# A change to a kernel

A Trainium2 kernel in raw Bass. Each change is traced through the code before it is run; then its result is given, and at the end why.

## The inputs

From the reference program:

~~~python
kernel_name = 'mk_macaron_d1_jaxref_r8_6c8691'
~~~

The reference program's inputs, by name, type and shape:

~~~text
L0_attn_x: float32 [2, 1024, 128]
L0_attn_Wq: float32 [128, 128]
L0_attn_Wk: float32 [128, 128]
L0_attn_Wv: float32 [128, 128]
L0_attn_Wo: float32 [128, 128]
L0_ffn_Wqkv: float32 [6, 128, 3072]
L0_ffn_q_scale: float32 [6, 64]
L0_ffn_k_scale: float32 [6, 64]
L0_ffn_Wo: float32 [6, 1024, 128]
L0_ffn_ln_g: float32 [6, 128]
L0_ffn_ln_b: float32 [6, 128]
L0_ffn_W1: float32 [6, 128, 682]
L0_ffn_b1: float32 [6, 682]
L0_ffn_W2: float32 [6, 341, 128]
L0_ffn_b2: float32 [6, 128]
~~~

## The kernel

This version passes the check below. Parts that the changes do not touch are left out, as marked.

~~~python
from contextlib import ExitStack
import numpy as np
import concourse.bass as bass
from concourse import mybir
FP32 = mybir.dt.float32
BF16 = mybir.dt.bfloat16
INT32 = mybir.dt.int32
ALU = mybir.AluOpType
ACT = mybir.ActivationFunctionType
AX_X = mybir.AxisListType.X
P = 128
BATCH, SEQ, DIM = 2, 1024, 128
DEPTH, HEADS, DHEAD = 6, 16, 64
WINDOW = 32
INNER = HEADS * DHEAD
FF = int(DIM * 4 * 2 / 3)
FFB = [P, P, FF - 2 * P]
TILES = BATCH * SEQ // P
PAIRS = TILES // 2
TPB = SEQ // P
PADDED = WINDOW + SEQ
KEYS = 64 + WINDOW
QUAD = 4 * KEYS
BODIES = DEPTH * PAIRS
# ... lines 25 to 48 stand in the diff
def known(eng, value):
    return value if isinstance(value, int) else eng.snap(value)
def pair_column(n):
    p = n % PAIRS
    return p * (2 * P) + p // (PAIRS // 2) * WINDOW + WINDOW
# ... lines 54 to 60 left out
def spread(ap, shape):
    return ap.unsqueeze(2).broadcast_to(shape)
class Rsqrt:
# ... lines 64 to 67 left out
    def step(self):
        e, k = self.eng, self.k
        if k:
            e.wait_ge(self.done, self.count + k)
        if k == 0:
            i = e.tensor_scalar(self.xc, self.x, 1e-24, None, ALU.max)
        elif k == 1:
            i = e.tensor_scalar(self.y.bitcast(INT32), self.xc.bitcast(INT32), -0.5, RSQRT_MAGIC, ALU.mult, ALU.add)
        elif k % 3 == 2:
            i = e.scalar_tensor_tensor(self.a, self.y, -0.5, self.y, ALU.mult, ALU.mult)
        elif k % 3 == 0:
            i = e.tensor_tensor(self.b, self.a, self.xc, ALU.mult)
        else:
            i = e.scalar_tensor_tensor(self.y, self.b, 1.5, self.y, ALU.add, ALU.mult)
        i.then_inc(self.done, 1)
        self.k += 1
    def rest(self):
        while self.k < STEPS:
            self.step()
def layernorm_to_columns(nc, base, xT, ident, psum, name):
    with ExitStack() as ctx:
        sb = lambda n, s: ctx.enter_context(nc.sbuf_tensor(f"{name}_{n}", s, FP32))
        sem = lambda n: ctx.enter_context(nc.semaphore(f"{name}_{n}"))
        centred, square = sb("centred", [P, TILES, DIM]), sb("square", [P, TILES, DIM])
        mean, var, varc = sb("mean", [P, TILES]), sb("var", [P, TILES]), sb("varc", [P, TILES])
        rstd, ta, tb = sb("rstd", [P, TILES]), sb("ta", [P, TILES]), sb("tb", [P, TILES])
        stats, newton, normed, turned, evacuated = (sem(x) for x in ("stats", "newton", "normed", "turned", "evacuated"))
        block = ctx.enter_context(nc.Block())
        @block.vector
        def _(dve):
            full = [P, TILES, DIM]
# ... lines 99 to 126 left out
def add_half_of_columns(nc, base, xT, ident, psum, name):
    with ExitStack() as ctx:
        sem = lambda n: ctx.enter_context(nc.semaphore(f"{name}_{n}"))
# ... lines 130 to 144 left out
def stack(nc, dram, const, xT, psum, name):
# ... lines 146 to 148 left out
    with ctx:
        def sb(n, shape, dt=FP32):
            return ctx.enter_context(nc.sbuf_tensor(f"{name}_{n}", shape, dt))
        def sem(n):
            return ctx.enter_context(nc.semaphore(f"{name}_{n}"))
        w_qkv = sb("w_qkv", [P, 3 * INNER])
        w_o = sb("w_o", [P, INNER // P, DIM])
        w_1 = sb("w_1", [P, 2 * FF])
        w_2 = sb("w_2", [P, 3, DIM])
        ffn_cols = sb("ffn_cols", [P, 9])
        qk_scales = sb("qk_scales", [P, 4 * DHEAD])
        x1T = sb("x1T", [P, BATCH * PADDED])
# ... lines 161 to 170 stand in the diff
        qT = sb("qT", [P, 8, P])
        kT = sb("kT", [P, 2, 8, 2, WINDOW + P])
        v_tok = sb("v_tok", [P, 2, INNER])
        v_win = sb("v_win", [KEYS, 2, 2, INNER])
        top = sb("top", [P, HEADS])
        shifted = sb("shifted", [P, 4, QUAD])
        probs = sb("probs", [P, 4, QUAD])
        total, rtotal = sb("total", [P, HEADS]), sb("rtotal", [P, HEADS])
        probs_n = sb("probs_n", [P, 4, QUAD])
        pT = sb("pT", [KEYS, 4, 4 * P])
        oT = sb("oT", [P, 8, 2 * P])
# ... lines 182 to 188 stand in the diff
        xnT = sb("xnT", [P, 2 * P])
        up = sb("up", [P, 3, 2 * P])
        gate = sb("gate", [P, 3, 2 * P])
        hidden = sb("hidden", [P, 3, 2 * P])
        y2 = sb("y2", [P, 2 * P])
        proj_full, s_full, tr_full = sem("proj_full"), sem("s_full"), sem("tr_full")
        tr_evac, v_evac, squared, exp_done = sem("tr_evac"), sem("v_evac"), sem("squared"), sem("exp_done")
        zeroed = sem("zeroed")
# ... lines 197 to 219 stand in the diff
                sp.dma_start(w_1[:], dram["W1"][bass.ds(l, 1), :, :].rearrange("o p n -> p (o n)")).then_inc(ffn_loaded, 16)
                sp.dma_start(w_2[:, 0:2, :], dram["W2"][bass.ds(l, 1), 0:2 * P, :].rearrange("o (j p) n -> p (o j) n", p=P)).then_inc(ffn_loaded, 16)
                sp.dma_start(w_2[0:FFB[2], 2, :], dram["W2"][bass.ds(l, 1), 2 * P:FF, :].rearrange("o p n -> p (o n)")).then_inc(ffn_loaded, 16)
                sp.dma_start(ffn_cols[:], dram["ffn_cols"][bass.ds(l, 1), :, :].rearrange("o p n -> p (o n)")).then_inc(ffn_loaded, 16)
            def move_v(n, s):
                wait(sp, v_evac, 2 * (2 * n + s) + 2)
                now, before = v_tok[:, s, :], v_tok[:, 1 - s, :]
# ... lines 227 to 252 left out
            with sp.Fori(1, DEPTH - 1) as l:
                layer(l, False, False)
            layer(DEPTH - 1, False, True)
        @block.tensor
        def _(pe):
            def project(i, c):
# ... lines 259 to 270 stand in the diff
            def scores(n, s, q):
                i = 2 * n + s
                wait(pe, s_sub, 4 * i + q - 1)
                if q == 0:
                    pe.wait_ge(tr_evac, job(n, "AB"[s] + "KT0") + 1)
                    wait(pe, kprev_done, i)
# ... lines 277 to 286 left out
                last.then_inc(s_full, 1)
            def tenant(n, name):
                wait(pe, tr_evac, job(n, name) - 2)
                return psum[:, bank_of(n, name), :]
# ... lines 291 to 332 stand in the diff
                last.then_inc(tr_full, 1)
            def ffn_columns(n):
                bank = tenant(n, "B*XN")
                pe.wait_ge(xn_done, n)
                for t in range(2):
                    last = nc.tensor.transpose(bank[:, t * P:(t + 1) * P], xn_tok[:, t, :], ident[:])
                last.then_inc(tr_full, 1)
            def ffn_up(n, j):
                bank = tenant(n, f"B*H{j}")
                if j == 0:
                    pe.wait_ge(tr_evac, job(n, "B*XN") + 1)
                    pe.wait_ge(ffn_loaded, (n - 1) // PAIRS * 64 + 64)
                m = FFB[j]
                nc.tensor.matmul(bank[0:m, 0:2 * P], w_1[:, j * P:j * P + m], xnT[:], start=True, stop=True, skip_group_check=True)
                nc.tensor.matmul(bank[0:m, 2 * P:4 * P], w_1[:, FF + j * P:FF + j * P + m], xnT[:],
                                 start=True, stop=True, skip_group_check=True).then_inc(tr_full, 1)
            def ffn_down(n):
                bank = tenant(n, "B*FO")
                pe.wait_ge(hidden_done, 3 * n)
                for j, m in enumerate(FFB):
                    last = nc.tensor.matmul(bank[:, 0:2 * P], w_2[0:m, j, :], hidden[0:m, j, :], start=(j == 0), stop=(j == 2))
                last.then_inc(tr_full, 1)
            def turn(n):
                first = isinstance(n, int) and n == 0
# ... lines 357 to 404 stand in the diff
                ffn_up(BODIES, j)
            ffn_down(BODIES)
        @block.scalar
        def _(act):
            def evac(n, name):
                act.wait_ge(tr_full, job(n, name) + 1)
                return psum[:, bank_of(n, name), :]
            def evac_q(n, s, half):
                bank = evac(n, "AB"[s] + f"QT{half}")
                wait(act, s_full, 4 * (2 * n + s))
                nc.scalar.activation(qT[:, 4 * half:4 * half + 4, :], bank.rearrange("p (j t) -> p j t", j=4),
                                     ACT.Copy).then_inc(tr_evac, 1)
            def evac_k(n, s, half):
                bank = evac(n, "AB"[s] + f"KT{half}").rearrange("p (j t) -> p j t", j=4)
                act.wait_ge(zeroed, 2)
                for h2 in range(2):
                    r = slice(64 * h2, 64 * h2 + 64)
# ... lines 422 to 452 stand in the diff
                act.wait_ge(ffn_loaded, (n - 1) // PAIRS * 64 + 64)
                nc.scalar.activation(xnT[:], bank[:, 0:2 * P], ACT.Identity, bias=ffn_cols[:, 1:2], scale=ffn_cols[:, 0:1]).then_inc(tr_evac, 1)
            def evac_up(n, j):
                m = FFB[j]
                bank = evac(n, f"B*H{j}")
                wait(act, hidden_done, 3 * (n - 1))
                nc.scalar.activation(gate[0:m, j, :], bank[0:m, 2 * P:4 * P], ACT.Gelu, bias=ffn_cols[0:m, 5 + j:6 + j])
                nc.scalar.activation(up[0:m, j, :], bank[0:m, 0:2 * P], ACT.Identity, bias=ffn_cols[0:m, 2 + j:3 + j]).then_inc(tr_evac, 1)
            def evac_down(n):
                bank = evac(n, "B*FO")
                wait(act, x2_done, n - 1)
                nc.scalar.activation(y2[:], bank[:, 0:2 * P], ACT.Identity, bias=ffn_cols[:, 8:9]).then_inc(tr_evac, 1)
            def turn(n):
                first = isinstance(n, int) and n == 0
# ... lines 467 to 505 stand in the diff
                evac_up(BODIES, j)
            evac_down(BODIES)
        @block.vector
        def _(dve):
# ... lines 510 to 513 left out
            def top_of(n, s, q):
                dve.wait_ge(s_full, 4 * (2 * n + s) + q + 1)
                dve.tensor_reduce(top[:, 4 * q:4 * q + 4], heads4(s_bank(q)), AX_X, ALU.max).then_inc(max_done, 1)
            def subtract_top(n, s, q):
                i = 2 * n + s
                dve.wait_ge(max_done, 4 * i + q + 1)
# ... lines 520 to 534 stand in the diff
                if c == 0:
                    dve.wait_ge(tables_done, i + 1)
                wait(dve, qk_normed, 4 * (i - 1) + c + 1)
                straight_c = straight[:, c, :].rearrange("p (h d) -> p h d", d=DHEAD)
                crossed_c = crossed[:, c, :].rearrange("p (h d) -> p h d", d=DHEAD)
                hd = DHEAD // 2
                dve.tensor_tensor(straight_c, bank, cos.unsqueeze(1).broadcast_to([P, 8, DHEAD]), ALU.mult)
                for lo, hi in ((0, hd), (hd, 0)):
                    x = dve.tensor_tensor(crossed_c[:, :, lo:lo + hd], bank[:, :, hi:hi + hd],
                                          sin[:, lo:lo + hd].unsqueeze(1).broadcast_to([P, 8, hd]), ALU.mult)
                x.then_inc(rotary_done, 1)
                wait(dve, newton, STEPS * i)
                dve.tensor_reduce(norm2[:, 8 * c:8 * c + 8], squares[:, c, :].rearrange("p (h d) -> p h d", d=DHEAD),
                                  AX_X, ALU.add).then_inc(norm2_done, 1)
# ... lines 549 to 555 stand in the diff
                dve.tensor_scalar(kT[:, 1 - s, :, :, 0:WINDOW].rearrange("p j h t -> p (j h) t"),
# ... lines 557 to 584 stand in the diff
                dve.tensor_tensor(hidden[0:m, j, :], up[0:m, j, :], gate[0:m, j, :], ALU.mult).then_inc(hidden_done, 1)
            def ffn_residual(n):
                c = pair_column(n - 1)
                dve.wait_ge(tr_evac, job(n, "B*FO") + 1)
                dve.tensor_tensor(xT[:, bass.ds(c, 2 * P)], y2[:], x1T[:, bass.ds(c, 2 * P)], ALU.add).then_inc(x2_done, 1)
            def turn(n):
                first = isinstance(n, int) and n == 0
# ... lines 592 to 636 stand in the diff
            dve.memset(norm2[:], 1.0).then_inc(zeroed, 1)
            dve.memset(x1T[:], 0.0).then_inc(zeroed, 1)
            dve.wait_ge(zeroed, 4)
            shift(0, 0)
# ... lines 641 to 653 stand in the diff
        @block.gpsimd
        def _(pool):
            def fold(i, n, s):
                pool.wait_ge(scales_loaded, i // TILES * 16 + 16)
                wait(pool, norm2_done, 4 * (i - 1))
                at = (n % (TPB // 2) * 2 + s) * (4 * DHEAD)
                pool.tensor_tensor(turn_tables[:, s, :], tables[:, bass.ds(at, 4 * DHEAD)], qk_scales[:], ALU.mult).then_inc(tables_done, 1)
            def normalise(n, s, q):
# ... lines 662 to 668 stand in the diff
                pool.wait_ge(rotary_done, 4 * i + c + 1)
                pool.tensor_tensor(straight[:, c, :], straight[:, c, :], crossed[:, c, :], ALU.add).then_inc(qk_added, 1)
            def scale(i, c, turned):
                if c == 0:
                    pool.wait_ge(newton, STEPS * i + STEPS)
                    pool.wait_ge(qk_added, 4 * i + 4)
                wait(pool, tr_full, turned)
                pool.tensor_tensor(qk[:, c, :].rearrange("p (h d) -> p h d", d=DHEAD),
                                   straight[:, c, :].rearrange("p (h d) -> p h d", d=DHEAD),
                                   spread(rnorm[:, 8 * c:8 * c + 8], [P, 8, DHEAD]), ALU.mult).then_inc(qk_normed, 1)
            def turn(n):
                last = isinstance(n, int) and n == BODIES - 1
                for s in range(2):
                    more = not (last and s == 1)
# ... lines 683 to 695 stand in the diff
            for c in range(4):
                scale(0, c, 0)
            over_turns(pool, turn)
def window_attention(nc, dram, const, base, xT, psum):
    ident, ident16, masks = const["ident"], const["ident16"], const["masks"]
    HD = DIM // HEADS
    BLOCKS = 2 * TILES
    ctx = ExitStack()
    with ctx:
        def sb(n, shape, dt=FP32):
            return ctx.enter_context(nc.sbuf_tensor(f"wa_{n}", shape, dt))
        def sem(n):
            return ctx.enter_context(nc.semaphore(f"wa_{n}"))
# ... lines 709 to 712 left out
        v_win = sb("v_win", [KEYS, BLOCKS, DIM])
# ... lines 714 to 723 left out
        oT = sb("oT", [P, P])
        loaded, kv_full, kv_evac, q_spread = sem("loaded"), sem("kv_full"), sem("kv_evac"), sem("q_spread")
        s_full, max_done, s_sub, exp_done = sem("s_full"), sem("max_done"), sem("s_sub"), sem("exp_done")
        sum_done, rec_done, probs_normed = sem("sum_done"), sem("rec_done"), sem("probs_normed")
# ... lines 728 to 739 left out
        def _(pe):
# ... lines 741 to 766 left out
            def turn_probs(t, q):
                wait(pe, p_evac, 4 * t + q - 1)
                pe.wait_ge(probs_normed, 4 * t + q + 1)
                for h in range(4):
                    last = nc.tensor.transpose(psum[0:KEYS, 2 + q % 2, h * P:(h + 1) * P], probs_n[:, q, h * KEYS:(h + 1) * KEYS], ident[:])
                last.then_inc(p_turned, 1)
# ... lines 773 to 801 left out
        def _(act):
# ... lines 803 to 812 left out
            def exps(t, q):
                act.wait_ge(s_sub, 4 * t + q + 1)
                wait(act, probs_normed, 4 * (t - 1) + q + 1)
                nc.scalar.activation(probs[:, q, :], shifted[:, q, :], ACT.Exp).then_inc(exp_done, 1)
            def evac_p(t, q):
                act.wait_ge(p_turned, 4 * t + q + 1)
                nc.scalar.activation(pT[:, q, :], psum[0:KEYS, 2 + q % 2, :], ACT.Copy).then_inc(p_evac, 1)
# ... lines 820 to 836 left out
        def _(dve):
# ... lines 838 to 845 left out
            def sums(t, q):
                dve.wait_ge(exp_done, 4 * t + q + 1)
                dve.tensor_reduce(total[:, 4 * q:4 * q + 4], heads4(probs[:, q, :]), AX_X, ALU.add).then_inc(sum_done, 1)
                dve.wait_ge(sum_done, 4 * t + q + 1)
                wait(dve, probs_normed, 4 * (t - 1) + q + 1)
                dve.reciprocal(rtotal[:, 4 * q:4 * q + 4], total[:, 4 * q:4 * q + 4]).then_inc(rec_done, 1)
# ... lines 852 to 867 left out
        def _(pool):
# ... lines 869 to 876 left out
            def normalise(t, q):
                pool.wait_ge(rec_done, 4 * t + q + 1)
                wait(pool, p_turned, 4 * (t - 1) + q + 1)
                pool.tensor_tensor(heads4(probs_n[:, q, :]), heads4(probs[:, q, :]),
                                   spread(rtotal[:, 4 * q:4 * q + 4], [P, 4, KEYS]), ALU.mult).then_inc(probs_normed, 1)
# ... lines 882 to 895 left out
def macaron(nc, dram, out):
    ctx = ExitStack()
    with ctx:
        def sb(n, shape, dt=FP32):
            return ctx.enter_context(nc.sbuf_tensor(n, shape, dt))
# ... lines 901 to 907 left out
        psum = ctx.enter_context(nc.psum_tensor("psum", [P, 8, 512], FP32))
# ... lines 909 to 937 left out
def rotary_constants():
    f = np.float32
    half = np.arange(0, DHEAD, 2, dtype=f)
# ... lines 941 to 960 left out
def kernel(L0_attn_x, L0_attn_Wq, L0_attn_Wk, L0_attn_Wv, L0_attn_Wo, L0_ffn_Wqkv, L0_ffn_q_scale,
# ... lines 962 to 973 left out
    for part in range(2):
# ... lines 975 to 988 left out
    dram = {n: nc.dram_tensor(f"in_{n}", v.shape, mybir.dt.from_np(v.dtype), kind="ExternalInput").ap() for n, v in arrays.items()}
# ... lines 990 to 993 left out
~~~

## The check

Each version is built for the chip and then run in the instruction-level simulator with its race detector on. The run must end, and the outputs must be finite and agree with the reference within bounds. A version can fail by a data race, a semaphore race, a deadlock, NaN or inf, wrong values, a read of memory that it has not written, or a refusal by the build. The simulator fills memory that was never written with NaN and refuses most reads of bytes that still belong to an earlier tile. The race detector takes semaphore waits and drains, with what follows from them, as order. Queue order serves between TensorE's matmuls and transposes, except in the row-tile case below; on another engine it does not order a compute instruction's write after an earlier compute instruction's read, whatever the distance. It also counts as data races, when nothing orders them, two engines on one PSUM bank and 32-partition quadrant, reads included; two matmuls from different row tiles of one tiling mode into one bank and quadrant; and two Pool instructions in which different Q7 cores both read or both write the same 16 partitions, the cores being counted from each operand's start partition. A wait on an engine's compute instruction covers its earlier compute instructions. Most reads of SBUF or PSUM bytes last written under another tensor's name are refused, padding included.

## Change 1, to the kernel above

~~~diff
--- before.py
+++ after.py
@@ -25,24 +25,27 @@
 MASKED = -1.0e30
 RSQRT_MAGIC = float(0x5F3759DF)
 STEPS = 11
-CHUNKS = ["v0", "v1", "q0", "k0", "q1", "k1"]
-TURN_A = ["QT0", "KT0", "QT1", "KT1", "*XT", "PT0", "PT1", "OT0", "PT2", "PT3", "OT1"]
-TURN_B = ["QT0", "KT0", "QT1", "KT1", "*XN", "*H0", "*H1", "*H2", "PT0", "PT1", "OT0", "PT2", "PT3",
-          "OT1", "*FO", "WO"]
+CHUNKS = ["q0", "k0", "q1", "k1", "v0", "v1"]
+TURN_A = ["QT0", "KT0", "QT1", "KT1", "*PT0", "*PT1", "*PT2", "*OT0", "*PT3", "*OT1", "*WO"]
+TURN_B = ["QT0", "KT0", "QT1", "KT1", "*XT", "PT0", "PT1", "PT2", "OT0", "*XN", "PT3", "*H0", "*H1", "*H2",
+          "OT1", "*FO"]
 TURN = ["A" + x for x in TURN_A] + ["B" + x for x in TURN_B]
 FIRST_TURN = [x for x in TURN if "*" not in x]
+REST = ["A*PT0", "A*PT1", "A*PT2", "A*OT0", "A*PT3", "A*OT1", "A*WO", "B*XT", "B*XN", "B*H0", "B*H1", "B*H2", "B*FO"]
 SKIPPED = len(TURN) - len(FIRST_TURN)
 def job(n, name):
     if isinstance(n, int) and n == 0:
         return FIRST_TURN.index(name)
     if isinstance(n, int) and n == BODIES:
-        return len(TURN) * BODIES - SKIPPED + ["A*XT", "B*XN", "B*H0", "B*H1", "B*H2", "B*FO"].index(name)
+        return len(TURN) * BODIES - SKIPPED + REST.index(name)
     return n * len(TURN) + (TURN.index(name) - SKIPPED)
 def bank_of(n, name):
     if isinstance(n, int):
         return 5 + job(n, name) % 3
     return 5 + (TURN.index(name) - SKIPPED) % 3
-assert len(TURN) % 3 == 0 and SKIPPED % 3 == 0
+assert len(TURN) % 3 == 0
+def of_tile_before(s, name):
+    return "B" + name if s else "A*" + name
 def wait(eng, sem, value):
     if not (isinstance(value, int) and value <= 0):
         eng.wait_ge(sem, value)
@@ -161,10 +164,10 @@
         xs = sb("xs", [P, 2, P])
         turn_tables = sb("turn_tables", [P, 2, 4 * DHEAD])
         squares = sb("squares", [P, 4, 512])
-        norm2 = sb("norm2", [P, 2 * HEADS + 2])
-        norm2c = sb("norm2c", [P, 2 * HEADS + 2])
-        rnorm = sb("rnorm", [P, 2 * HEADS + 2])
-        na, nb = sb("na", [P, 2 * HEADS + 2]), sb("nb", [P, 2 * HEADS + 2])
+        norm2 = sb("norm2", [P, 2 * HEADS])
+        norm2c = sb("norm2c", [P, 2 * HEADS])
+        rnorm = sb("rnorm", [P, 2 * HEADS])
+        na, nb = sb("na", [P, 2 * HEADS]), sb("nb", [P, 2 * HEADS])
         straight = sb("straight", [P, 4, 512])
         crossed = sb("crossed", [P, 4, 512])
         qk = sb("qk", [P, 4, 512])
@@ -182,7 +185,7 @@
         y1 = sb("y1", [P, 2 * P])
         xs2 = sb("xs2", [P, 2 * P])
         x_tok = sb("x_tok", [P, 2, P])
-        lmean = sb("lmean", [P, 2])
+        lmean, lvar, lvarc, rstd, la, lb = (sb(x, [P, 2]) for x in ("lmean", "lvar", "lvarc", "rstd", "la", "lb"))
         xc_tok = sb("xc_tok", [P, 2, P])
         lsq = sb("lsq", [P, 2, P])
         xn_tok = sb("xn_tok", [P, 2, P])
@@ -197,23 +200,25 @@
         xs_done, max_done, s_sub, sum_done, rec_done = (sem(x) for x in ("xs_done", "max_done", "s_sub", "sum_done", "rec_done"))
         rotary_done, norm2_done, newton = sem("rotary_done"), sem("norm2_done"), sem("newton")
         kprev_done, x1_done, xs2_done, ln_done, xn_done = (sem(x) for x in ("kprev_done", "x1_done", "xs2_done", "ln_done", "xn_done"))
-        hidden_done, x2_done = sem("hidden_done"), sem("x2_done")
+        hidden_done, x2_done, ln_newton = sem("hidden_done"), sem("x2_done"), sem("ln_newton")
         tables_done, probs_normed, qk_added, qk_normed = (sem(x) for x in ("tables_done", "probs_normed", "qk_added", "qk_normed"))
-        qkv_loaded, scales_loaded, wo_loaded, ffn_loaded, v_moved = (sem(x) for x in ("qkv_loaded", "scales_loaded", "wo_loaded", "ffn_loaded", "v_moved"))
+        loaded = {x: sem(x + "_loaded") for x in "qkv"}
+        scales_loaded, wo_loaded, ffn_loaded, v_moved = (sem(x) for x in ("scales_loaded", "wo_loaded", "ffn_loaded", "v_moved"))
         block = ctx.enter_context(nc.Block())
         def s_bank(q):
             return psum[:, 3 + q % 2, 0:QUAD]
         @block.sync
         def _(sp):
             def load_qkv(l):
-                folded, l = known(sp, TILES * l), known(sp, l)
-                wait(sp, proj_full, known(sp, 6 * TILES * l))
-                sp.dma_start(w_qkv[:], dram["Wqkv"][bass.ds(l, 1), :, :].rearrange("o p n -> p (o n)")).then_inc(qkv_loaded, 16)
-                wait(sp, tables_done, folded)
+                for part, chunks_done in enumerate((3, 4, 6)):
+                    at = slice(part * INNER, (part + 1) * INNER)
+                    wait(sp, proj_full, known(sp, 6 * TILES * l - 6 + chunks_done) if not isinstance(l, int) or l else 0)
+                    sp.dma_start(w_qkv[:, at], dram["Wqkv"][bass.ds(l, 1), :, at].rearrange("o p n -> p (o n)")).then_inc(loaded["qkv"[part]], 16)
+                wait(sp, tables_done, TILES * l)
                 sp.dma_start(qk_scales[:], dram["qk_scales"][bass.ds(l, 1), :, :].rearrange("o p n -> p (o n)")).then_inc(scales_loaded, 16)
             def load_wo(l):
                 if not (isinstance(l, int) and l == 0):
-                    wait(sp, tr_full, known(sp, job(PAIRS * l - 1, "BWO") + 1))
+                    wait(sp, tr_full, known(sp, job(PAIRS * l, "A*WO") + 1))
                 sp.dma_start(w_o[:], dram["Wo"][bass.ds(l, 1), :, :].rearrange("o (j p) n -> p (o j) n", p=P)).then_inc(wo_loaded, 16)
             def load_ffn(l):
                 wait(sp, x2_done, known(sp, PAIRS * l))
@@ -259,12 +264,14 @@
                 if c == 0:
                     pe.wait_ge(xs_done, i + 1)
                 at = {"v": 2 * INNER, "q": 0, "k": INNER}[CHUNKS[c][0]] + 512 * int(CHUNKS[c][1])
-                if c < 3:
-                    wait(pe, norm2_done, 4 * (i - 1) + 2 + c)
-                elif c < 5:
-                    wait(pe, v_evac, 2 * i + c - 2)
+                if c == 0:
+                    wait(pe, norm2_done, 4 * i)
+                elif c < 3:
+                    wait(pe, v_evac, 2 * (i - 1) + c)
                 else:
-                    wait(pe, norm2_done, 4 * i + 1)
+                    wait(pe, norm2_done, 4 * i + c - 2)
+                if CHUNKS[c][1] == "0":
+                    pe.wait_ge(loaded[CHUNKS[c][0]], i // TILES * 16 + 16)
                 par = 0 if isinstance(i, int) and i == 0 else project.parity
                 nc.tensor.matmul(psum[:, c % 3, :], xs[:, par, :], w_qkv[:, at:at + 512],
                                  start=True, stop=True).then_inc(proj_full, 1)
@@ -291,42 +298,41 @@
             def turn_qk(n, s, what, half):
                 name = "AB"[s] + what + str(half)
                 bank = tenant(n, name)
-                c = CHUNKS.index(what[0].lower() + str(half)) - 2
+                c = CHUNKS.index(what[0].lower() + str(half))
                 pe.wait_ge(qk_normed, 4 * (2 * n + s) + c + 1)
                 for j in range(4):
                     last = nc.tensor.transpose(bank[:, j * P:(j + 1) * P], qk[:, c, j * P:(j + 1) * P], ident[:])
                 last.then_inc(tr_full, 1)
             def turn_probs(n, s, q):
-                bank = tenant(n, "AB"[s] + f"PT{q}")
-                pe.wait_ge(probs_normed, 4 * (2 * n + s) + q + 1)
+                bank = tenant(n, of_tile_before(s, f"PT{q}"))
+                pe.wait_ge(probs_normed, 4 * (2 * n + s - 1) + q + 1)
                 for h in range(4):
                     last = nc.tensor.transpose(bank[0:KEYS, h * P:(h + 1) * P], probs_n[:, q, h * KEYS:(h + 1) * KEYS], ident[:])
                 last.then_inc(tr_full, 1)
             def times_v(n, s, half):
-                name = "AB"[s] + f"OT{half}"
-                bank = tenant(n, name)
-                pe.wait_ge(tr_evac, job(n, "AB"[s] + f"PT{2 * half + 1}") + 1)
+                bank = tenant(n, of_tile_before(s, f"OT{half}"))
+                pe.wait_ge(tr_evac, job(n, of_tile_before(s, f"PT{2 * half + 1}")) + 1)
                 if half == 0:
-                    pe.wait_ge(v_moved, 48 * (2 * n + s) + 48)
+                    pe.wait_ge(v_moved, 48 * (2 * n + s))
                 for pr in range(4):
                     for b in range(2):
                         for h2 in range(2):
                             h = 8 * half + 2 * pr + h2
                             last = nc.tensor.matmul(
                                 bank[64 * h2:64 * h2 + 64, pr * P + 64 * b:pr * P + 64 * b + 64],
-                                v_win[:, s, b, h * DHEAD:(h + 1) * DHEAD],
+                                v_win[:, 1 - s, b, h * DHEAD:(h + 1) * DHEAD],
                                 pT[:, h // 4, h % 4 * P + 64 * b:h % 4 * P + 64 * b + 64],
                                 start=True, stop=True, skip_group_check=True)
                 last.then_inc(tr_full, 1)
             def times_wo(n):
-                bank = tenant(n, "BWO")
-                pe.wait_ge(tr_evac, job(n, "BOT1") + 1)
-                pe.wait_ge(wo_loaded, n // PAIRS * 16 + 16)
+                bank = tenant(n, "A*WO")
+                pe.wait_ge(tr_evac, job(n, "A*OT1") + 1)
+                pe.wait_ge(wo_loaded, (n - 1) // PAIRS * 16 + 16)
                 for j in range(8):
                     last = nc.tensor.matmul(bank[:, 0:2 * P], w_o[:, j, :], oT[:, j, :], start=(j == 0), stop=(j == 7))
                 last.then_inc(tr_full, 1)
             def ffn_tokens(n):
-                bank = tenant(n, "A*XT")
+                bank = tenant(n, "B*XT")
                 pe.wait_ge(xs2_done, n)
                 for t in range(2):
                     last = nc.tensor.transpose(bank[:, t * P:(t + 1) * P], xs2[:, t * P:(t + 1) * P], ident[:])
@@ -357,48 +363,60 @@
                 last = isinstance(n, int) and n == BODIES - 1
                 for s in range(2):
                     more = not (last and s == 1)
+                    before = not (first and s == 0)
+                    ffn = not first and s == 1
                     i1 = 2 * n + s + 1
                     project.parity = 1 - s
                     for half in range(2):
                         turn_qk(n, s, "QT", half)
                         turn_qk(n, s, "KT", half)
-                    if not first:
-                        (ffn_columns if s else ffn_tokens)(n)
+                    if more:
+                        project(i1, 0)
                     scores(n, s, 0)
+                    if ffn:
+                        ffn_tokens(n)
+                    if more:
+                        project(i1, 1)
                     scores(n, s, 1)
-                    if more:
-                        if s == 1:
-                            pe.wait_ge(qkv_loaded, (n + 1) // PAIRS * 16 + 16)
-                        project(i1, 0)
-                        project(i1, 1)
+                    if before:
+                        turn_probs(n, s, 0)
+                        turn_probs(n, s, 1)
+                    if more:
+                        project(i1, 2)
                     scores(n, s, 2)
-                    if more:
-                        project(i1, 2)
+                    if before:
+                        turn_probs(n, s, 2)
+                    if more:
+                        project(i1, 3)
                     scores(n, s, 3)
-                    if more:
-                        project(i1, 3)
-                    if s and not first:
-                        ffn_up(n, 0)
+                    if before:
+                        times_v(n, s, 0)
+                    if ffn:
+                        ffn_columns(n)
+                    if before:
+                        turn_probs(n, s, 3)
                     if more:
                         project(i1, 4)
-                    if s and not first:
-                        ffn_up(n, 1)
+                    if ffn:
+                        for j in range(3):
+                            ffn_up(n, j)
+                    if before:
+                        times_v(n, s, 1)
                     if more:
                         project(i1, 5)
-                    if s and not first:
-                        ffn_up(n, 2)
-                    for half in range(2):
-                        turn_probs(n, s, 2 * half)
-                        turn_probs(n, s, 2 * half + 1)
-                        times_v(n, s, half)
-                    if s:
-                        if not first:
-                            ffn_down(n)
+                    if ffn:
+                        ffn_down(n)
+                    if s == 0 and not first:
                         times_wo(n)
-            pe.wait_ge(qkv_loaded, 16)
             for c in range(6):
                 project(0, c)
             over_turns(pe, turn)
+            for q in (0, 1, 2):
+                turn_probs(BODIES, 0, q)
+            times_v(BODIES, 0, 0)
+            turn_probs(BODIES, 0, 3)
+            times_v(BODIES, 0, 1)
+            times_wo(BODIES)
             ffn_tokens(BODIES)
             ffn_columns(BODIES)
             for j in range(3):
@@ -422,31 +440,31 @@
                     last = nc.scalar.activation(kT[r, s, 4 * half:4 * half + 4, h2, WINDOW:], bank[r], ACT.Copy)
                 last.then_inc(tr_evac, 1)
             def evac_v(i, par, c):
+                act.wait_ge(proj_full, 6 * i + 5 + c)
+                wait(act, v_moved, 48 * i)
+                nc.scalar.activation(v_tok[:, par, 512 * c:512 * c + 512], psum[:, 1 + c, :], ACT.Copy).then_inc(v_evac, 1)
+            def square(i, c):
                 act.wait_ge(proj_full, 6 * i + c + 1)
-                wait(act, v_moved, 48 * i)
-                nc.scalar.activation(v_tok[:, par, 512 * c:512 * c + 512], psum[:, c, :], ACT.Copy).then_inc(v_evac, 1)
-            def square(i, c):
-                act.wait_ge(proj_full, 6 * i + c + 3)
                 wait(act, norm2_done, 4 * (i - 1) + c + 1)
-                nc.scalar.activation(squares[:, c, :], psum[:, (c + 2) % 3, :], ACT.Square).then_inc(squared, 1)
+                nc.scalar.activation(squares[:, c, :], psum[:, c % 3, :], ACT.Square).then_inc(squared, 1)
             def exps(n, s, q):
                 i = 2 * n + s
                 act.wait_ge(s_sub, 4 * i + q + 1)
                 wait(act, probs_normed, 4 * (i - 1) + q + 1)
                 nc.scalar.activation(probs[:, q, :], shifted[:, q, :], ACT.Exp, scale=8.0).then_inc(exp_done, 1)
             def evac_p(n, s, q):
-                bank = evac(n, "AB"[s] + f"PT{q}")
+                bank = evac(n, of_tile_before(s, f"PT{q}"))
                 nc.scalar.activation(pT[:, q, :], bank[0:KEYS, :], ACT.Copy).then_inc(tr_evac, 1)
             def evac_o(n, s, half):
-                bank = evac(n, "AB"[s] + f"OT{half}")
-                nc.scalar.activation(oT[:, 4 * half:4 * half + 4, s * P:(s + 1) * P], bank.rearrange("p (j t) -> p j t", j=4),
+                bank = evac(n, of_tile_before(s, f"OT{half}"))
+                nc.scalar.activation(oT[:, 4 * half:4 * half + 4, (1 - s) * P:(2 - s) * P], bank.rearrange("p (j t) -> p j t", j=4),
                                      ACT.Copy).then_inc(tr_evac, 1)
             def evac_wo(n):
-                bank = evac(n, "BWO")
-                wait(act, x1_done, n)
+                bank = evac(n, "A*WO")
+                wait(act, x1_done, n - 1)
                 nc.scalar.activation(y1[:], bank[:, 0:2 * P], ACT.Copy).then_inc(tr_evac, 1)
             def evac_ffn_tokens(n):
-                bank = evac(n, "A*XT")
+                bank = evac(n, "B*XT")
                 nc.scalar.activation(x_tok[:], bank[:, 0:2 * P].rearrange("p (t d) -> p t d", t=2), ACT.Copy).then_inc(tr_evac, 1)
             def evac_ffn_columns(n):
                 bank = evac(n, "B*XN")
@@ -467,39 +485,61 @@
                 last = isinstance(n, int) and n == BODIES - 1
                 for s in range(2):
                     more = not (last and s == 1)
+                    before = not (first and s == 0)
+                    ffn = not first and s == 1
                     i1 = 2 * n + s + 1
                     for half in range(2):
                         evac_q(n, s, half)
                         evac_k(n, s, half)
-                    if not first:
-                        (evac_ffn_columns if s else evac_ffn_tokens)(n)
+                    if more:
+                        square(i1, 0)
+                    if ffn:
+                        evac_ffn_tokens(n)
                     exps(n, s, 0)
+                    if more:
+                        square(i1, 1)
+                    if before:
+                        evac_p(n, s, 0)
+                        evac_p(n, s, 1)
                     exps(n, s, 1)
                     if more:
+                        square(i1, 2)
+                    if before:
+                        evac_p(n, s, 2)
+                    exps(n, s, 2)
+                    if more:
+                        square(i1, 3)
+                    exps(n, s, 3)
+                    if before:
+                        evac_o(n, s, 0)
+                    if ffn:
+                        evac_ffn_columns(n)
+                    if before:
+                        evac_p(n, s, 3)
+                    if more:
                         evac_v(i1, 1 - s, 0)
+                    if ffn:
+                        for j in range(3):
+                            evac_up(n, j)
+                    if before:
+                        evac_o(n, s, 1)
+                    if more:
                         evac_v(i1, 1 - s, 1)
-                    exps(n, s, 2)
-                    if more:
-                        square(i1, 0)
-                    exps(n, s, 3)
-                    for c in range(3):
-                        if more:
-                            square(i1, c + 1)
-                        if s and not first:
-                            evac_up(n, c)
-                    for half in range(2):
-                        evac_p(n, s, 2 * half)
-                        evac_p(n, s, 2 * half + 1)
-                        evac_o(n, s, half)
-                    if s:
-                        if not first:
-                            evac_down(n)
+                    if ffn:
+                        evac_down(n)
+                    if s == 0 and not first:
                         evac_wo(n)
+            for c in range(4):
+                square(0, c)
             evac_v(0, 0, 0)
             evac_v(0, 0, 1)
-            for c in range(4):
-                square(0, c)
             over_turns(act, turn)
+            for q in (0, 1, 2):
+                evac_p(BODIES, 0, q)
+            evac_o(BODIES, 0, 0)
+            evac_p(BODIES, 0, 3)
+            evac_o(BODIES, 0, 1)
+            evac_wo(BODIES)
             evac_ffn_tokens(BODIES)
             evac_ffn_columns(BODIES)
             for j in range(3):
@@ -520,15 +560,17 @@
                 wait(dve, exp_done, 4 * (i - 1) + q + 1)
                 dve.tensor_tensor(heads4(shifted[:, q, :]), heads4(s_bank(q)), spread(top[:, 4 * q:4 * q + 4], [P, 4, KEYS]),
                                   ALU.subtract).then_inc(s_sub, 1)
-            def sums(n, s, q):
+            def sum_of(n, s, q):
                 i = 2 * n + s
                 dve.wait_ge(exp_done, 4 * i + q + 1)
                 dve.tensor_reduce(total[:, 4 * q:4 * q + 4], heads4(probs[:, q, :]), AX_X, ALU.add).then_inc(sum_done, 1)
+            def invert_sum(n, s, q):
+                i = 2 * n + s
                 dve.wait_ge(sum_done, 4 * i + q + 1)
                 wait(dve, probs_normed, 4 * (i - 1) + q + 1)
                 dve.reciprocal(rtotal[:, 4 * q:4 * q + 4], total[:, 4 * q:4 * q + 4]).then_inc(rec_done, 1)
             def rotate(i, par, c):
-                bank = psum[:, (c + 2) % 3, :].rearrange("p (h d) -> p h d", d=DHEAD)
+                bank = psum[:, c % 3, :].rearrange("p (h d) -> p h d", d=DHEAD)
                 t = turn_tables[:, par, :].rearrange("p (f d) -> p f d", f=4)
                 cos, sin = t[:, 2 * (c % 2), :], t[:, 2 * (c % 2) + 1, :]
                 dve.wait_ge(squared, 4 * i + c + 1)
@@ -549,7 +591,7 @@
             def norms(i):
                 dve.wait_ge(norm2_done, 4 * i + 4)
                 wait(dve, qk_normed, 4 * i)
-                Rsqrt(dve, newton, STEPS * i, norm2[:], norm2c[:], rnorm[:], na[:], nb[:]).rest()
+                return Rsqrt(dve, newton, STEPS * i, norm2[:], norm2c[:], rnorm[:], na[:], nb[:])
             def previous_keys(n, s):
                 dve.wait_ge(tr_evac, job(n, "AB"[s] + "KT1") + 1)
                 keep = 1.0 if s == 0 else inside[:, bass.ds((n + 1) % (TPB // 2), 1)]
@@ -557,28 +599,35 @@
                                   kT[:, s, :, :, P:P + WINDOW].rearrange("p j h t -> p (j h) t"), keep, None, ALU.mult).then_inc(kprev_done, 1)
             def attention_residual(n):
                 c = pair_column(n - 1)
-                dve.wait_ge(tr_evac, job(n - 1, "BWO") + 1)
+                dve.wait_ge(tr_evac, job(n, "A*WO") + 1)
                 dve.tensor_tensor(x1T[:, bass.ds(c, 2 * P)], y1[:], xT[:, bass.ds(c, 2 * P)], ALU.add).then_inc(x1_done, 1)
                 dve.wait_ge(x1_done, n)
                 dve.tensor_scalar(xs2[0:64, :], x1T[0:64, bass.ds(c, 2 * P)], 1.0, None, ALU.mult)
                 dve.tensor_scalar(xs2[64:P, :], x1T[64:P, bass.ds(c - 1, 2 * P)], 1.0, None, ALU.mult).then_inc(xs2_done, 1)
-            def layernorm_stats(n):
+            def layernorm(n, step):
                 full = [P, 2, P]
-                dve.wait_ge(tr_evac, job(n, "A*XT") + 1)
-                dve.tensor_reduce(lmean[:], x_tok[:], AX_X, ALU.add).then_inc(ln_done, 1)
-                dve.wait_ge(ln_done, 6 * (n - 1) + 1)
-                dve.tensor_scalar(lmean[:], lmean[:], -1.0 / DIM, None, ALU.mult).then_inc(ln_done, 1)
-                dve.wait_ge(ln_done, 6 * (n - 1) + 2)
-                dve.tensor_tensor(xc_tok[:], x_tok[:], spread(lmean[:], full), ALU.add).then_inc(ln_done, 1)
-                dve.wait_ge(ln_done, 6 * (n - 1) + 3)
-                dve.tensor_tensor(lsq[:], xc_tok[:], xc_tok[:], ALU.mult).then_inc(ln_done, 1)
-                dve.wait_ge(ln_done, 6 * (n - 1) + 4)
-                dve.tensor_reduce(norm2[:, 2 * HEADS:], lsq[:], AX_X, ALU.add).then_inc(ln_done, 1)
-                dve.wait_ge(ln_done, 6 * (n - 1) + 5)
-                dve.tensor_scalar(norm2[:, 2 * HEADS:], norm2[:, 2 * HEADS:], 1.0 / DIM, 1e-5, ALU.mult, ALU.add).then_inc(ln_done, 1)
-            def layernorm_apply(n, i):
-                dve.wait_ge(newton, STEPS * i + STEPS)
-                dve.tensor_tensor(xn_tok[:], xc_tok[:], spread(rnorm[:, 2 * HEADS:], [P, 2, P]), ALU.mult).then_inc(xn_done, 1)
+                if step == 0:
+                    dve.wait_ge(tr_evac, job(n, "B*XT") + 1)
+                    x = dve.tensor_reduce(lmean[:], x_tok[:], AX_X, ALU.add)
+                else:
+                    dve.wait_ge(ln_done, 6 * (n - 1) + step)
+                if step == 1:
+                    x = dve.tensor_scalar(lmean[:], lmean[:], -1.0 / DIM, None, ALU.mult)
+                if step == 2:
+                    x = dve.tensor_tensor(xc_tok[:], x_tok[:], spread(lmean[:], full), ALU.add)
+                if step == 3:
+                    x = dve.tensor_tensor(lsq[:], xc_tok[:], xc_tok[:], ALU.mult)
+                if step == 4:
+                    x = dve.tensor_reduce(lvar[:], lsq[:], AX_X, ALU.add)
+                if step == 5:
+                    x = dve.tensor_scalar(lvar[:], lvar[:], 1.0 / DIM, 1e-5, ALU.mult, ALU.add)
+                x.then_inc(ln_done, 1)
+            def layernorm_rsqrt(n):
+                dve.wait_ge(ln_done, 6 * n)
+                return Rsqrt(dve, ln_newton, STEPS * (n - 1), lvar[:], lvarc[:], rstd[:], la[:], lb[:])
+            def layernorm_apply(n):
+                dve.wait_ge(ln_newton, STEPS * n)
+                dve.tensor_tensor(xn_tok[:], xc_tok[:], spread(rstd[:], [P, 2, P]), ALU.mult).then_inc(xn_done, 1)
             def gated(n, j):
                 m = FFB[j]
                 dve.wait_ge(tr_evac, job(n, f"B*H{j}") + 1)
@@ -592,45 +641,98 @@
                 last = isinstance(n, int) and n == BODIES - 1
                 for s in range(2):
                     more = not (last and s == 1)
+                    ffn = not first and s == 1
                     i1 = 2 * n + s + 1
-                    ffn = not first
-                    if ffn and s == 0:
+                    if ffn:
                         attention_residual(n)
-                    for q in range(2):
-                        top_of(n, s, q)
-                        subtract_top(n, s, q)
-                    if ffn and s == 0:
-                        layernorm_stats(n)
+                    top_of(n, s, 0)
+                    subtract_top(n, s, 0)
+                    if more:
+                        rotate(i1, 1 - s, 0)
+                    if ffn:
+                        layernorm(n, 0)
+                    top_of(n, s, 1)
+                    if ffn:
+                        layernorm(n, 1)
+                    subtract_top(n, s, 1)
+                    if ffn:
+                        layernorm(n, 2)
+                    if more:
+                        rotate(i1, 1 - s, 1)
+                    if ffn:
+                        layernorm(n, 3)
+                    sum_of(n, s, 0)
+                    if ffn:
+                        layernorm(n, 4)
                     top_of(n, s, 2)
+                    if ffn:
+                        layernorm(n, 5)
                     subtract_top(n, s, 2)
-                    sums(n, s, 0)
-                    if more:
-                        rotate(i1, 1 - s, 0)
+                    root = layernorm_rsqrt(n) if ffn else None
+                    invert_sum(n, s, 0)
+                    if ffn:
+                        root.step()
+                    if more:
+                        rotate(i1, 1 - s, 2)
+                    if ffn:
+                        root.step()
                     top_of(n, s, 3)
+                    if ffn:
+                        root.step()
                     subtract_top(n, s, 3)
-                    sums(n, s, 1)
-                    if more:
-                        rotate(i1, 1 - s, 1)
-                    sums(n, s, 2)
-                    if more:
-                        rotate(i1, 1 - s, 2)
-                    sums(n, s, 3)
-                    if ffn and s == 1:
-                        gated(n, 0)
+                    if ffn:
+                        root.step()
+                    sum_of(n, s, 1)
+                    if ffn:
+                        root.step()
+                    invert_sum(n, s, 1)
                     if more:
                         rotate(i1, 1 - s, 3)
+                    roots = norms(i1) if more else None
+                    if more:
+                        roots.step()
+                    sum_of(n, s, 2)
+                    if more:
+                        roots.step()
+                    if ffn:
+                        root.step()
+                    invert_sum(n, s, 2)
+                    if more:
+                        roots.step()
+                    if ffn:
+                        root.step()
+                    sum_of(n, s, 3)
+                    if more:
+                        roots.step()
+                    if ffn:
+                        root.step()
+                    invert_sum(n, s, 3)
+                    if more:
+                        roots.step()
+                    if ffn:
+                        root.step()
+                    if more:
                         previous_keys(n, s)
-                    if ffn and s == 1:
-                        gated(n, 1)
-                    if more:
-                        norms(i1)
-                    if ffn and s == 0:
-                        layernorm_apply(n, i1)
-                    if ffn and s == 1:
-                        gated(n, 2)
+                        roots.step()
+                    if ffn:
+                        root.step()
+                    if more:
+                        roots.step()
+                    if ffn:
+                        root.step()
+                    if more:
+                        roots.step()
+                    if ffn:
+                        layernorm_apply(n)
+                    if more:
+                        roots.step()
                     if not last:
                         shift(n + 1, s)
-                    if ffn and s == 1:
+                    if more:
+                        roots.rest()
+                    if ffn:
+                        for j in range(3):
+                            gated(n, j)
                         ffn_residual(n)
             dve.memset(kT[:], 0.0).then_inc(zeroed, 1)
             dve.memset(v_tok[:], 0.0).then_inc(zeroed, 1)
@@ -641,13 +743,13 @@
             shift(0, 1)
             for c in range(4):
                 rotate(0, 0, c)
-            norms(0)
+            norms(0).rest()
             over_turns(dve, turn)
             attention_residual(BODIES)
-            layernorm_stats(BODIES)
-            dve.wait_ge(ln_done, 6 * BODIES)
-            Rsqrt(dve, newton, STEPS * 2 * BODIES, norm2[:], norm2c[:], rnorm[:], na[:], nb[:]).rest()
-            layernorm_apply(BODIES, 2 * BODIES)
+            for step in range(6):
+                layernorm(BODIES, step)
+            layernorm_rsqrt(BODIES).rest()
+            layernorm_apply(BODIES)
             for j in range(3):
                 gated(BODIES, j)
             ffn_residual(BODIES)
@@ -662,7 +764,7 @@
                 i = 2 * n + s
                 pool.wait_ge(rec_done, 4 * i + q + 1)
                 if not (isinstance(i, int) and i == 0):
-                    wait(pool, tr_full, (job(n, f"APT{q}") if s else job(n - 1, f"BPT{q}")) + 1)
+                    pool.wait_ge(tr_full, job(n, of_tile_before(s, f"PT{q}")) + 1)
                 pool.tensor_tensor(heads4(probs_n[:, q, :]), heads4(probs[:, q, :]),
                                    spread(rtotal[:, 4 * q:4 * q + 4], [P, 4, KEYS]), ALU.mult).then_inc(probs_normed, 1)
             def add(i, c):
@@ -683,13 +785,15 @@
                     i1 = 2 * n + s + 1
                     if more:
                         fold(i1, n + s, 1 - s)
-                    for q in range(4):
-                        normalise(n, s, q)
+                    for q in range(3):
                         if more:
                             add(i1, q)
-                    if more:
+                        normalise(n, s, q)
+                    if more:
+                        add(i1, 3)
                         for c in range(4):
                             scale(i1, c, job(n, "AB"[s] + "KT1") + 1)
+                    normalise(n, s, 3)
             fold(0, 0, 0)
             for c in range(4):
                 add(0, c)
~~~

### Trace

1. The diff in order.
 - `CHUNKS` becomes q0,k0,q1,k1,v0,v1. `TURN_A`, `TURN_B` and `REST` renumber the jobs of banks 5 to 7.
 - `norm2`, `norm2c`, `rnorm`, `na` and `nb` lose two columns; `lvar`…`lb` and `ln_newton` are new.
 - `qkv_loaded` splits into three semaphores, and the `w_qkv` load in `load_qkv` into three DMAs. `load_wo` waits on a later job.
 - PE: `project` waits; probs, V product and Wo move one tile later.
 - ACT: `evac_v` and `square` banks; `evac_p`, `evac_o` and `evac_wo` move later.
 - DVE: `sums` split; layernorm gets its own Rsqrt, interleaved.
 - Pool: `normalise` wait and order.

2. Job numbers. `TURN_A` has 11 names and `TURN_B` 16, so 27, a multiple of 3. Starred names number 7+6=13, so the first turn has 14 jobs. `job(1,"AQT0")` = 27-13 = 14, continuous. With `BODIES`=48, the tail starts at 27*48-13 = 1283 = 14+27*47. PE and ACT orders, s=0: QT0,KT0,QT1,KT1,PT0,PT1,PT2,OT0,PT3,OT1,WO. For s=1: the four, XT,PT0..2,OT0,XN,PT3,H0..2,OT1,FO. The tail follows `REST`. For n=0, s=1 the names `BPT0`…`BOT1` carry no star. All agree. `tenant` waits for `job - 2`, so the job three earlier has left the bank.

3. Projection banks `c % 3`.
 - c=0 reuses bank 0 after k1 of tile i-1: `4 * i` norm2 counts.
 - c=1,2 follow v0,v1 of tile i-1: `2 * (i - 1) + c`.
 - c=3,4,5 follow q0,k0,q1: `4 * i + c - 2` gives 4i+1, 4i+2, 4i+3.
 The norm2 increment follows the DVE reads, which waited on `squared`, so both readers are covered. `evac_v` reads bank `1 + c` after `6 * i + 5 + c`, which is chunks 4 and 5. At i=0 the first three waits vanish, and no earlier tile of this stack occupied those banks.

4. Weights. The q part waits for 6*16*l-6+3, after q0,k0,q1 of the last tile; k for 4 chunks; v for 6. PE waits on the matching semaphore at each half 0, with `i // TILES * 16 + 16`. Each semaphore has one DMA in flight, as the Trainium skill advises on DMA semaphores.

5. Can `v_win` be overwritten while the delayed `times_v` reads it? `move_v` shows a wait on `v_evac` 2i+2. In turn i-1, ACT runs `evac_o(…, 1)` of tile i-2 before `evac_v(i, …, 1)`. That evacuation waited for the V matmuls of tile i-2, the last reader of slot s. The read side: `v_moved` 48*i means tiles 0..i-1 moved, and tile i's moves cannot count early, because `evac_v(i)` itself waits for 48*i. Slot `1 - s` is the previous tile's. Closed.

6. `pT`, `oT`, `y1`. `evac_p` follows the previous turn's `evac_o` on ACT, which waited for the matmul. `evac_o` writes columns (1-s)*P: s=1 gives 0..127 for the pair's first tile, s=0 of the next turn gives 128..255; `times_wo` waits for `A*OT1`, thus all four. The next write follows `evac_wo`, which waited for Wo. `y1` waits `x1_done` n-1, its last reader. `wo_loaded` uses (n-1)//8, and `load_wo(l)` waits for `A*WO` of turn 8l, the last use of layer l-1.

7. `probs_n[q]`: `normalise` of tile i waits for the transpose of tile i-1 in the same turn (i=1: `job(0,"BPT0")`+1 = 9). PE's transpose needs `probs_normed` 4(i-1)+q+1, from Pool's previous turn. No cycle. `scale` comes before `normalise(…, 3)`, so on Pool the next turn's `qk` is not held behind PT3.

8. Layernorm. New tiles `lvar`, `lvarc`, `rstd`, `la`, `lb` are each written before being read: step 4 writes `lvar`, Rsqrt k=0 writes `lvarc`, k=1 `rstd`. Steps wait for `ln_done` 6(n-1)+step; the root starts at 6n. Root steps per body: five up to `sum_of(1)`, four through `invert_sum(3)`, two after: 11 = `STEPS`, before `layernorm_apply` waits 11n. `roots` takes nine, then `rest()`. `rstd` and `xc_tok` are rewritten only after `xn_done`, XN, H and `gated` of the earlier turn.

9. A middle s=1 turn for deadlock. DVE's residual needs `A*WO`, at the end of s=0. PE: proj0, scores0, then XT on `xs2_done`. ACT: square0, XT, exps0. DVE: sub0, rotate0, ln0. Next top1 needs scores1, after proj1 on last turn's `v_evac`. top2 needs PT0, PT1, proj2; PT1's bank needs KT1 evacuated. top3 needs PT2 (XT evacuated) and proj3, on rotate0. rotate3 needs square3, after exps2, after sub2, already issued. XN needs `xn_done`; everything before the apply needs, of ACT and PE, only ACT through exps3 and PE through scores3. Then PT3, proj4, H0..2, OT1, proj5, FO match ACT's p3, v0, H, o1, v1, FO. It advances.

10. SP. In turn 8l, s=0, ACT's `evac_v(16l+1, …)` waits for `v_moved` 48*(16l+1) before o1, hence before `A*WO`. So `load_wo(l)` hangs if it is issued ahead of `move_v(8l, 0)`. The body of `layer` that orders these is left out. The printed lines do not show that order, so no fault follows. The `load_qkv` waits need only tile 16l-3 moved, less than before.

11. Remaining lifetimes. `kT[s]` overwritten by `evac_k` is covered: `s_full` 4i implies scores of i-1, which waited `kprev_done` i-1. `total` and `probs` return through `rec_done` and `probs_normed`. `qk` waits for KT1's transpose. `xs[s]` last feeds `project(i, 5)`, ahead on PE of the scores that DVE has waited for. `evac_v` over the `v_tok` memset is ordered by `xs_done`, after `zeroed` 4. SBUF and semaphore growth is tiny.

12. Weighing. No printed line gives a race, wrong index or cycle. The riskiest new access is the delayed read of `v_win[:, 1 - s]`, closed by ACT running `evac_o(n, s, 1)` before `evac_v(i1, 1 - s, 1)`. The residual risk is a hang at `load_wo`, dependent on unprinted order. The forecast is a pass.

Verdict before the run: it passes the check (chance of passing: 72 in 100).

### Result

The version passed the check.

## Why change 1 passed

A near version failed with a semaphore race:

~~~text
SemaphoreRace: PE (I-480) waits for semaphore $135 f1_qkv_loaded >= 16, which can be met by SP (I-160) (incremented it to 16) and also by SP (I-162) (incremented it to 48): on hardware the wait may pass after either.
~~~

From that version to this one:

~~~diff
--- before.py
+++ after.py
@@ -203,7 +203,7 @@
         hidden_done, x2_done, ln_newton = sem("hidden_done"), sem("x2_done"), sem("ln_newton")
         tables_done, probs_normed, qk_added, qk_normed = (sem(x) for x in ("tables_done", "probs_normed", "qk_added", "qk_normed"))
-        qkv_loaded, scales_loaded, wo_loaded, ffn_loaded, v_moved = (sem(x) for x in ("qkv_loaded", "scales_loaded", "wo_loaded", "ffn_loaded", "v_moved"))
+        loaded = {x: sem(x + "_loaded") for x in "qkv"}
+        scales_loaded, wo_loaded, ffn_loaded, v_moved = (sem(x) for x in ("scales_loaded", "wo_loaded", "ffn_loaded", "v_moved"))
         block = ctx.enter_context(nc.Block())
-        LOADS = [16, 32, None, None, 48, None]
         def s_bank(q):
             return psum[:, 3 + q % 2, 0:QUAD]
@@ -214,5 +214,5 @@
                     at = slice(part * INNER, (part + 1) * INNER)
                     wait(sp, proj_full, known(sp, 6 * TILES * l - 6 + chunks_done) if not isinstance(l, int) or l else 0)
-                    sp.dma_start(w_qkv[:, at], dram["Wqkv"][bass.ds(l, 1), :, at].rearrange("o p n -> p (o n)")).then_inc(qkv_loaded, 16)
+                    sp.dma_start(w_qkv[:, at], dram["Wqkv"][bass.ds(l, 1), :, at].rearrange("o p n -> p (o n)")).then_inc(loaded["qkv"[part]], 16)
                 wait(sp, tables_done, TILES * l)
                 sp.dma_start(qk_scales[:], dram["qk_scales"][bass.ds(l, 1), :, :].rearrange("o p n -> p (o n)")).then_inc(scales_loaded, 16)
@@ -271,6 +271,6 @@
                 else:
                     wait(pe, norm2_done, 4 * i + c - 2)
-                if LOADS[c] is not None:
-                    pe.wait_ge(qkv_loaded, i // TILES * 48 + LOADS[c])
+                if CHUNKS[c][1] == "0":
+                    pe.wait_ge(loaded[CHUNKS[c][0]], i // TILES * 16 + 16)
                 par = 0 if isinstance(i, int) and i == 0 else project.parity
                 nc.tensor.matmul(psum[:, c % 3, :], xs[:, par, :], w_qkv[:, at:at + 512],
~~~

The place most easily broken is the split weight load. `load_qkv` now issues three DMAs into `w_qkv` per layer, and PE must know which part of `w_qkv` has landed. The version that passes gives each part its own semaphore, `.then_inc(loaded["qkv"[part]], 16)`, and PE waits on `loaded[CHUNKS[c][0]]` for `i // TILES * 16 + 16` at each half 0. Each semaphore then has one DMA per layer. The next layer's DMA on it is issued only after the `proj_full` count for chunks that PE projects after passing the earlier wait.

The near version put all three on `qkv_loaded` and waited for 16, 32 and 48. Its message says the wait for 16 can be met by SP I-160, which took it to 16, and also by I-162, which took it to 48. For the first layer the `proj_full` wait is 0 and skipped, so the three DMAs are in flight together. The Trainium skill's DMA page states the rule: DMAs sharing a semaphore can fill each other's count, since each engine posts its own +1; one semaphore per in-flight slot. PE could then have multiplied by q weights not yet loaded. That harm on a chip is not run, but the page reports stale reads from this pattern.

The trace in hindsight. Step 4 decided it: "PE waits on the matching semaphore at each half 0", one DMA in flight on each. Its counts recount: with l=1, 6*16-6+3 = 93, the q0, k0 and q1 chunks of tile 15 done.

Step 12 named the `v_win` read as riskiest; the near run shows the load semaphores were at least as exposed.

Step 10 rested on left-out lines of `layer`, and step 5 on `move_v` lines partly left out. The pass settles the doubt about a hang at `load_wo` for the simulator: the run ended.

To carry over. When one DMA is split into several that may be in flight together, check that each consumer's wait is on a semaphore only its own part increments, or that every increment the wait does not count is ordered after the wait or after the increments it counts.
